# A change to a kernel

A Trainium2 kernel in raw Bass. Each change is traced through the code before it is run; then its result is given, and at the end why.

## The inputs

From the reference program:

~~~python
kernel_name = 'mk_decoder_preln_d2_seqx_r4_f2d535'
~~~

The reference program's inputs, by name, type and shape:

~~~text
x: float32 [8, 256, 256]
ctx_1024: float32 [8, 256, 256]
mask_SxS2_ik0: int32 [256, 256]
L0_attn_W_Q: float32 [256, 1024]
L0_attn_b_Q: float32 [1024]
L0_attn_W_K: float32 [256, 256]
L0_attn_b_K: float32 [256]
L0_attn_W_V: float32 [256, 256]
L0_attn_b_V: float32 [256]
L0_attn_sink_scalars: float32 [64]
L0_attn_v_nulls: float32 [4, 256]
L0_attn_W_O: float32 [4, 256, 256]
L0_attn_W_O_bias: float32 [4, 256]
L0_xattn_Wq: float32 [256, 256]
L0_xattn_bq: float32 [256]
L0_xattn_Wk: float32 [256, 256]
L0_xattn_bk: float32 [256]
L0_xattn_Wv: float32 [256, 256]
L0_xattn_bv: float32 [256]
L0_xattn_scale: float32 [1, 1, 256]
L0_ffn_Wq: float32 [16, 64, 256]
L0_ffn_Wk: float32 [16, 64, 256]
L0_ffn_Wv: float32 [8, 64, 256]
L0_ffn_Ws: float32 [16, 8, 256]
L0_ffn_Wd: float32 [16, 8, 256]
L0_ffn_Wo: float32 [8, 256, 64]
L1_attn_context: float32 [2, 512, 192]
L1_attn_Wq: float32 [256, 1024]
L1_attn_Wk: float32 [192, 1024]
L1_attn_Wv: float32 [192, 1024]
L1_attn_Wout: float32 [1024, 256]
L1_attn_bout: float32 [256]
L1_xattn_w_q: float32 [256, 1024]
L1_xattn_w_k: float32 [256, 1024]
L1_xattn_w_v: float32 [256, 1024]
L1_xattn_out_w: float32 [256, 1024]
L1_xattn_out_b: float32 [256]
L1_ffn_w_in: float32 [1024, 256]
L1_ffn_w_out: float32 [256, 512]
L1_ffn_w1: float32 [1024, 256]
L1_ffn_w2: float32 [8, 256, 512]
L1_ffn_wg: float32 [2, 256]
L1_ffn_we: float32 [8, 256]
L1_ffn_gb: float32 [2]
L1_ffn_eb: float32 [8]
~~~

## The kernel

This version passes the check below. Parts that the changes do not touch are left out, as marked.

~~~python
from contextlib import ExitStack
import itertools
import math
import numpy as np
import concourse.bass as bass
from concourse import mybir
F32 = mybir.dt.float32
I32 = mybir.dt.int32
F32R = mybir.dt.float32r
ALU = mybir.AluOpType
ACT = mybir.ActivationFunctionType
AX = mybir.AxisListType
# ... lines 13 to 18 left out
class Scope:
# ... lines 20 to 23 left out
    def sb(self, name, shape, dtype=F32):
        return self.stack.enter_context(self.nc.sbuf_tensor(f"{self.prefix}_{name}", shape, dtype))
    def sem(self, name):
        handle = Scope.semaphores.enter_context(self.nc.semaphore(f"{self.prefix}_{name}"))
# ... lines 28 to 31 left out
class Steps:
    def __init__(self, eng, sem, base=0, per=None):
        self.eng, self.sem, self.base, self.per, self.n = eng, sem, base, per, 0
# ... lines 35 to 37 left out
    def wait(self):
        self.eng.wait_ge(self.sem, self.base + self.n)
    def link(self, instruction):
        self.did(instruction)
        self.wait()
    def end(self):
        assert self.per is None or self.n == self.per, (self.n, self.per)
def alone(eng, sem, value, passed):
    eng.wait_ge(sem, value)
# ... lines 47 to 51 left out
HERE, AHEAD, OLD = "new", "ahead", "old"
def wait(eng, sem, value):
    if not isinstance(value, int) or value > 0:
        eng.wait_ge(sem, value)
def wait_alone(eng, sem, value, passed):
    if not isinstance(value, int) or value > 0:
        alone(eng, sem, value, passed)
# ... lines 59 to 65 left out
def units(b, lag, new, old, count=16):
# ... lines 67 to 78 left out
def normalise(nc, norm, x_all, xnT_all, ident, psum, loads, loaded):
    with ExitStack() as stack:
        run = norm.runs
        norm.runs += 1
# ... lines 83 to 92 left out
        variance_ready, std_ready = norm.variance_ready, norm.std_ready
        normalised, transposed, copied = norm.normalised, norm.transposed, norm.copied
        block = stack.enter_context(nc.Block())
        @block.sync
        def _(sp):
# ... lines 98 to 100 left out
        def _(dve):
            step = Steps(dve, norm.own, run * (TILES + 3))
# ... lines 103 to 105 left out
            step.wait()
# ... lines 107 to 119 left out
        def _(pe):
# ... lines 121 to 128 left out
        def _(act):
            act.wait_ge(variance_ready, run + 1)
            act.activation(std[:], mean_var[:, :, 1], ACT.Sqrt, bias=eps[:, 0:1]).then_inc(std_ready, 1)
            with act.Fori(0, B) as b:
                for t in range(TT):
                    act.wait_ge(transposed[t], b0 + b + 1)
                    act.activation(xnT_all[:, bass.ds(b, 1), :, t * P:(t + 1) * P], psT[:, t, 0:CC, :],
                                   ACT.Copy).then_inc(copied[t], 1)
BR, NH, DH = 4, 16, 16
PAIRS_OF_HEADS, QUADS, SLOTS = NH // 2, NH // 4, 3
PAIR_RING = 4
COLS = T + P
VCOLS = 32
# ... lines 142 to 162 stand in the diff
    place = i if when == HERE else 4 + i if kind == "k" else 6 + i
    return b * ROTATED + 6 + place
def quad_at(b, at, new, old):
    if at >= 0:
        return (at, b * QUADS + at) if new else None
    return (QUADS + at, b * QUADS + at) if old else None
def attention0(nc, norm, x_all, xnT_all, ident, psum, a):
    with ExitStack() as stack:
# ... lines 171 to 192 left out
        v1 = s.sb("v1", [P, TT, NH, VCOLS])
        e = s.sb("e", [P, SLOTS, 1024])
        w = s.sb("w", [P, PAIR_RING, 2, BR, COLS])
        sumT = s.sb("sumT", [P, 2, BR * T])
        ctx = s.sb("ctx", [P, BR * TT, NH, DH + 1])
        total = s.sb("total", [P, BR * TT, NH])
# ... lines 199 to 206 stand in the diff
        rot_made, v_taken, norm_taken, turn_taken, out_taken = (
            s.sem(n) for n in ("rot_made", "v_taken", "norm_taken", "turn_taken", "out_taken"))
        rotated, ksq_ready, ln_k, knorm_ready, knormed, kheads_ready = (
            s.sem(n) for n in ("rotated", "ksq_ready", "ln_k", "knorm_ready", "knormed", "kheads_ready"))
        scored, exp_done, ln_done, capped, silu_done, weights_done, summed, sums_taken = (
            s.sem(n) for n in ("scored", "exp_done", "ln_done", "capped", "silu_done", "weights_done", "summed",
                               "sums_taken"))
        regrouped, regroup_taken = s.sem("regrouped"), s.sem("regroup_taken")
# ... lines 215 to 225 left out
        normalise(nc, norm, x_all, xnT_all, ident, psum, loads, loaded)
        block = stack.enter_context(nc.Block())
        @block.sync
        def _(sp):
# ... lines 230 to 233 left out
        def _(pe):
            pe.wait_ge(loaded, 16 * len(loads))
            def score_slot(bb, step, x):
                n, g = bb * PAIRS_OF_HEADS + step, step // 4
                if x == 0 and step % 4 == 0:
                    pe.wait_ge(kheads_ready, bb * 2 + g + 1)
                    pe.wait_ge(rotated, bb * ROTATED + 6 + 4 * g)
                if not isinstance(n, int) or n > 0:
                    pe.wait_ge(capped, (n - 1) * SLOTS + x + 1)
# ... lines 243 to 251 left out
                else:
                    for h in range(2):
                        pe.matmul(psum[:, 4 + h, :], kT_half[rows[h], step % 2, g, P:T], qT[rows[h], g, :, P:T],
                                  start=True, stop=False)
                    for h in range(2):
# ... lines 257 to 272 stand in the diff
                ins.then_inc(summed, 1)
# ... lines 274 to 289 stand in the diff
                        for v, weights in enumerate((wk, wks) if kind == "k" else (wq, wqs)):
                            for c in range(CC):
# ... lines 292 to 298 stand in the diff
                            for c in range(CC):
# ... lines 300 to 319 stand in the diff
                        for k in range(4):
                            lo = 8 * (4 * (i % 2) + k)
# ... lines 322 to 350 stand in the diff
            act.preload_act_table_set("natural_log_exp_and_others")
            act.wait_ge(consts, 1)
# ... lines 353 to 362 stand in the diff
                        if new:
                            act.wait_ge(scored, n + 1)
# ... lines 365 to 373 stand in the diff
                            act.activation(ksq[:], ksq[:], ACT.Exp, scale=-0.5, bias=ln_quarter[:, 0:1]).then_inc(knorm_ready, 1)
                        quad = quad_at(b, step // 2 - 1, new, old) if (step % 2, x) == (0, 0) else None
                        if quad:
                            k, n = quad
                            act.wait_ge(capped, (n * 2 + 2) * SLOTS)
                            for pair in range(2):
# ... lines 380 to 386 stand in the diff
            pool.wait_ge(consts, 1)
            def head_rows(g):
                for odd in range(2):
# ... lines 390 to 392 left out
            def body(b, new, ahead, old):
                exists = {HERE: new, AHEAD: ahead, OLD: old}
                per_batch = PAIRS_OF_HEADS * SLOTS
                for step, x in itertools.product(range(PAIRS_OF_HEADS), range(EVEN_POINTS)):
                    if new and (step, x) == (0, 0):
# ... lines 398 to 404 stand in the diff
                            r = rotations(b, kind, i, when)
                            out = kT[:, i, :] if kind == "k" else qT[:, g, i, :]
                            alone(pool, rot_made, r + 1, passed)
                            if kind == "k":
                                wait_alone(pool, kheads_ready, b * 2 + 2, passed)
                            else:
                                wait_alone(pool, scored, (b * 2 + (1 if when == AHEAD else 0)) * per_batch // 2, passed)
# ... lines 412 to 418 left out
                        if kind == "regroup" and i % 2:
                            bb = b if when == HERE else b - 1
# ... lines 421 to 423 left out
                            alone(pool, regroup_taken, bb * REGROUPS + i + 1, passed)
# ... lines 425 to 432 left out
                            alone(pool, inverted, n4 + 1, passed)
                            for t in range(TT):
                                inv = total[:].rearrange("p (r t) h -> p r t h", t=TT)[:, :, t, heads]
# ... lines 436 to 442 stand in the diff
                        alone(pool, knormed, b + 2, passed)
                        head_rows(0)
                    if old and (step, x) == (5, 0):
# ... lines 446 to 449 left out
        def _(dve):
# ... lines 451 to 454 left out
            step.did(dve.memset(v1[:, :, :, DH + 1:VCOLS], 0.0))
# ... lines 456 to 459 left out
            step.did(dve.tensor_scalar(sinks_eps[:], by_head, 1e-6 * SILU_SCALE, None, ALU.add))
            step.did(dve.tensor_tensor(vnull[:], vnull[:], by_head.unsqueeze(3).to_broadcast([P, BR, NH, DH]), ALU.mult))
            step.link(dve.tensor_tensor(bo[:, 0:2, :], bo[:, 0:2, :], bo[:, 2:4, :], ALU.add))
# ... lines 463 to 470 stand in the diff
                    ps = spare.rearrange("p (v t) -> p v t", v=2)
                    dve.wait_ge(projected, r + 1)
                    wait(dve, rotated, r - 1)
# ... lines 474 to 476 left out
                    ins.then_inc(rot_made, 1)
                elif kind == "v":
                    dve.wait_ge(v_done, bb + 1)
                    wait(dve, summed, b * QUADS * 2)
                    for t in range(TT):
                        ins = dve.tensor_tensor(v1[:, t, :, 0:DH], spare[:, t * D:(t + 1) * D].rearrange("p (h d) -> p h d", d=DH),
                                                bv[:].rearrange("p (h d) -> p h d", d=DH), ALU.add)
                    ins.then_inc(v_taken, 1)
                elif kind == "norm":
                    dve.wait_ge(norm_done, bb + 1)
                    dve.tensor_scalar(ksq[:].rearrange("p g t -> p (g t)"), spare, 1e-6, None, ALU.max).then_inc(norm_taken, 1)
                elif kind == "regroup":
                    bb = b if when == HERE else b - 1
                    q4 = i // 2
                    heads = slice(4 * q4, 4 * q4 + 4)
                    dve.wait_ge(regrouped, bb * REGROUPS + i + 1)
                    wait(dve, null_added, bb * 4)
                    dve.tensor_copy(ctx[:, 4 * (i % 2):4 * (i % 2) + 4, heads, :],
                                    spare.rearrange("p (a h d) -> p a h d", a=4, h=4)[:, :, :, 0:DH + 1])\
                       .then_inc(regroup_taken, 1)
                    if i % 2:
                        n4 = bb * 4 + q4
                        dve.wait_ge(regroup_taken, bb * REGROUPS + i + 1)
                        wait(dve, ctx_ready, bb * 4)
# ... lines 501 to 508 left out
                elif kind == "out":
                    dve.wait_ge(out_done, b)
                    dve.wait_ge(x_biased, b)
# ... lines 512 to 523 stand in the diff
                dve.wait_ge(silu_done, n * 4 + head + 1)
                for r in range(BR):
                    part = w[:, (2 * k + pair) % PAIR_RING, h, r, :]
                    col = r * NH + 4 * k + pair + 2 * h
                    ins = dve.scalar_tensor_tensor(part, part, sinks[:, col:col + 1], part, ALU.is_ge, ALU.mult)
                if head == 3:
                    ins.then_inc(weights_done, 1)
            def cap(b, step, x):
                n = (b * PAIRS_OF_HEADS + step) * SLOTS + x
                if x == 0 and step % 2 == 0:
                    wait(dve, summed, (b * QUADS + step // 2 - 1) * 2)
# ... lines 535 to 542 left out
                    by_branch = lambda z: z.rearrange("p (n t) -> p n t", n=2 * BR)
                    ins = dve.scalar_tensor_tensor(wu[:, :, :, T:COLS].rearrange("p h r t -> p (h r) t"),
                                                   by_branch(e[:, x, :]), CAP, by_branch(psS[x]), ALU.min, ALU.max)
                ins.then_inc(capped, 1)
# ... lines 547 to 564 stand in the diff
HEADS_IN_CHUNK = P // (D // XH)
def linear_attention(nc, norm, x_all, xnT_all, ident, psum, a):
    with ExitStack() as stack:
        s = Scope(nc, stack, "x0")
# ... lines 569 to 589 left out
        q_turned, qT_ready, out_ready, out_taken = (s.sem(n) for n in ("q_turned", "qT_ready", "out_ready", "out_taken"))
# ... lines 591 to 595 left out
        normalise(nc, norm, x_all, xnT_all, ident, psum, loads, loaded)
        block = stack.enter_context(nc.Block())
        @block.sync
        def _(sp):
# ... lines 600 to 605 left out
        def _(pe):
            pe.wait_ge(loaded, 16 * len(loads))
            with pe.Fori(0, B) as b:
                pe.wait_ge(x_here, b * 16 + 16)
                pe.wait_ge(ctx_here, b * 16 + 16)
                pe.wait_ge(out_taken, b)
# ... lines 612 to 636 left out
        def _(act):
# ... lines 638 to 643 left out
            with act.Fori(0, B) as b:
# ... lines 645 to 656 left out
                act.activation(qT[:], psum[:, 4, :].rearrange("p (c t) -> p c t", c=CC), ACT.Copy).then_inc(qT_ready, 1)
        @block.vector
        def _(dve):
# ... lines 660 to 666 left out
            with dve.Fori(0, B) as b:
                step = Steps(dve, own_dve, b * 9, 9)
                step.wait()
                dve.wait_ge(out_taken, b)
# ... lines 671 to 712 left out
                dve.tensor_tensor(x_b, x_b, o[:], ALU.add).then_inc(out_taken, 1)
                step.end()
def scores_softmax_value_order(units):
    for u in range(units + 2):
        if u < units:
            yield "scores", u
        if 1 <= u <= units:
            yield "turn", u - 1
# ... lines 721 to 745 left out
SW_BEFORE = {0: [("qk", 4, HERE, 5), ("gate", 0, AHEAD, 6)],
             1: [("qk", 5, HERE, 5), ("mix", 1, HERE, 7), ("mix", 2, HERE, 6)],
             2: [("qk", 6, HERE, 5), ("spread", 0, HERE, 6)],
             3: [("regather", 0, OLD, 7), ("regather", 1, OLD, 5), ("regather", 2, OLD, 6)],
             4: [("u", 0, OLD, 6), ("spread", 2, HERE, 7)],
             5: [("u", 1, OLD, 6), ("spread", 3, HERE, 7)],
             6: [("out", 0, OLD, 6), ("pv", 1, AHEAD, 7)],
             7: [("qk", 2, AHEAD, 5), ("qk", 3, AHEAD, 6)]}
SW_BETWEEN = {0: [("mix", 0, HERE, 7)],
              1: [("mix", 3, HERE, 7)],
              2: [("spread", 1, HERE, 7), ("pv", 0, AHEAD, 6)],
              3: [("regather", 3, OLD, 7), ("qk", 7, HERE, 5)],
              4: [("qk", 0, AHEAD, 5)],
              5: [("qk", 1, AHEAD, 5)]}
def last_in_banks(new, ahead, old):
    exists = {HERE: new, AHEAD: ahead, OLD: old}
    last = {}
    for p in range(SPAIRS):
        for kind, i, when, bank in SW_BEFORE.get(p, []) + SW_BETWEEN.get(p, []):
            if exists[when]:
                last[bank] = kind, i, when
# ... lines 767 to 781 left out
def switch_attention(nc, norm, x_all, xnT_all, ident, psum, a, ended):
    with ExitStack() as stack:
# ... lines 784 to 793 left out
        normalise(nc, norm, x_all, xnT_all, ident, psum, loads, loaded)
# ... lines 795 to 817 left out
        qk_ready, qk_taken, mixed, mixed_taken, spread, v_taken = (
            s.sem(n) for n in ("qk_ready", "qk_taken", "mixed", "mixed_taken", "spread", "v_taken"))
        scored, max_ready, exp_done, inverted, scaled, turned, turned_taken, summed, attn_taken = (
            s.sem(n) for n in ("scored", "max_ready", "exp_done", "inverted", "scaled", "turned", "turned_taken",
                               "summed", "attn_taken"))
        regathered, regather_taken, u_ready, uT_taken, out_ready, out_taken = (
            s.sem(n) for n in ("regathered", "regather_taken", "u_ready", "uT_taken", "out_ready", "out_taken"))
# ... lines 825 to 827 left out
        batch_of = {HERE: 0, AHEAD: 1, OLD: -1}
        READS = 16 * (GROUP + 1)
        @block.sync
        def _(sp):
            sp.dma_start(xnT[:], xnT_all[:, 0]).then_inc(x_here, 16)
            def body(b, more):
                rows = bass.ds(b * T, T)
                sp.wait_ge(chosen, b + 1)
                wait(sp, mixed, b * MIXES)
# ... lines 837 to 849 left out
                wait(sp, u_ready, b * TT)
# ... lines 851 to 858 left out
        def _(pool):
# ... lines 860 to 863 left out
            def body(b, new, ahead, old):
# ... lines 865 to 876 left out
        def _(pe):
            pe.wait_ge(loaded, 16 * len(loads))
            taken = {"qk": (qk_taken, QK_ITEMS), "gate": (gates_taken, 1), "pv": (pv_taken, TT), "mix": (mixed_taken, MIXES),
                     "spread": (v_taken, SPREADS), "regather": (regather_taken, REGATHERS), "u": (uT_taken, TT),
                     "out": (out_taken, 1)}
            free = {}
            def beside_pair(b, kind, i, when, bank):
                bb = b + batch_of[when]
                if bank in free:
                    pe.wait_ge(*free[bank])
                sem, per = taken[kind]
                free[bank] = sem, bb * per + i + 1
# ... lines 889 to 946 left out
            def body(b, new, ahead, old):
                exists = {HERE: new, AHEAD: ahead, OLD: old}
                free.clear()
                if new or old:
                    before = (False, True, False) if not old else (True, new, not ahead)
                    for bank, (kind, i, when) in last_in_banks(*before).items():
                        sem, per = taken[kind]
                        free[bank] = sem, (b - 1 + batch_of[when]) * per + i + 1
                turning, valuing = list(units(b, 2, new, old, SPAIRS)), list(units(b, 3, new, old, SPAIRS))
                for p in range(SPAIRS):
                    n = b * SPAIRS + p
                    if new:
                        if p % 2 == 0:
                            pe.wait_ge(qk_taken, b * QK_ITEMS + p + 2)
                        wait(pe, exp_done, n)
# ... lines 962 to 970 left out
                    if turning[p]:
                        k, n = turning[p]
                        pe.wait_ge(scaled, n + 1)
                        wait(pe, turned_taken, n)
# ... lines 975 to 984 left out
                    if valuing[p]:
                        k, n = valuing[p]
                        if k % 2 == 0:
                            pe.wait_ge(v_taken, (b if p >= 3 else b - 1) * SPREADS + k // 2 + 1)
                        pe.wait_ge(turned_taken, n + 1)
                        wait(pe, attn_taken, n)
# ... lines 991 to 994 left out
                        ins.then_inc(summed, 1)
            over_batches(pe, body)
        @block.scalar
        def _(act):
            def body(b, new, ahead, old):
                exists = {HERE: new, AHEAD: ahead, OLD: old}
                turning = list(units(b, 2, new, old, SPAIRS))
                for p in range(SPAIRS):
                    n = b * SPAIRS + p
                    def take(kind, i, when, bank):
                        bb = b + batch_of[when]
                        if kind == "qk":
                            act.wait_ge(qk_ready, bb * QK_ITEMS + i + 1)
                            m = i // 2
                            act.activation((qT, kT)[i % 2][:, 2 * m:2 * m + 2, :],
                                           psum[:, bank, :].rearrange("p (j t) -> p j t", j=2),
                                           ACT.Copy, scale=(SDH ** -0.5 if i % 2 == 0 else 1.0)).then_inc(qk_taken, 1)
                        elif kind == "pv":
                            act.wait_ge(pv_ready, bb * TT + i + 1)
                            wait(act, stored, bb * 48)
                            act.activation(pv[:, i, :], psum[:, bank, :], ACT.Copy).then_inc(pv_taken, 1)
                    if new:
                        act.wait_ge(max_ready, n + 1)
                        wait(act, turned, n + 1 - WRING)
# ... lines 1019 to 1026 left out
                    if ahead and p == 1:
                        act.wait_ge(gates_taken, b + 2)
                        wait(act, chosen, b + 1)
                        act.activation(sig[:], gate[:].rearrange("p g e -> p (g e)").rearrange("p (t n) -> p t n", t=TT)[:, :, 0:SG],
                                       ACT.Exp, scale=-1.0).then_inc(sig_ready, 1)
                    if turning[p]:
                        k, n = turning[p]
                        act.wait_ge(turned, n + 1)
                        wait(act, summed, n - 1)
                        act.activation(turned_w[:, k % 2].rearrange("p h j t -> p h (j t)"), psum[:, T0:T0 + 2, :],
                                       ACT.Copy).then_inc(turned_taken, 1)
# ... lines 1038 to 1042 left out
        def _(dve):
            dve.wait_ge(loaded, 16 * len(loads))
            STEPS = TOP2_STEPS + 2
            def body(b, new, ahead, old):
                exists = {HERE: new, AHEAD: ahead, OLD: old}
                inverting, finishing = list(units(b, 1, new, old, SPAIRS)), list(units(b, 3, new, old, SPAIRS))
                choose = Steps(dve, own_gates, (b + 1) * STEPS, STEPS)
                def take(kind, i, when, bank):
                    bb = b + batch_of[when]
                    here = psum[:, bank, :]
                    if kind == "gate":
                        dve.wait_ge(gated, bb + 1)
                        wait(dve, sig_ready, bb)
# ... lines 1056 to 1061 left out
                    elif kind == "spread":
                        dve.wait_ge(spread, bb * SPREADS + i + 1)
                        dve.tensor_copy(v[:, :, 4 * i:4 * i + 4, :].rearrange("p t h d -> p h t d"),
                                        here.rearrange("p (h t d) -> p h t d", h=4, t=TT)).then_inc(v_taken, 1)
# ... lines 1066 to 1073 left out
                    elif kind == "out":
                        dve.wait_ge(out_ready, bb + 1)
                        x_b = x_all[:, bass.ds(bb * TT, TT), :]
                        dve.tensor_tensor(x_b, here.rearrange("p (t d) -> p t d", t=TT), x_b, ALU.add).then_inc(out_taken, 1)
                for p in range(SPAIRS):
# ... lines 1079 to 1095 left out
                    if ahead and p == 3:
# ... lines 1097 to 1100 left out
                        wait(dve, stored, (b + 1) * 48)
# ... lines 1102 to 1109 left out
                    if finishing[p]:
                        k, n = finishing[p]
                        dve.wait_ge(summed, n + 1)
# ... lines 1113 to 1127 left out
def take_turned_output(act, psum, oT, turned, turned_taken, b):
    for n in range(4):
        act.wait_ge(turned, b * 4 + n + 1)
        act.activation(oT[:, n // 2, 4 * (n % 2):4 * (n % 2) + 4, :], psum[:, n, :].rearrange("p (k n) -> p k n", n=P),
                       ACT.Copy).then_inc(turned_taken, 1)
# ... lines 1133 to 1136 left out
def attention1(nc, norm, x_all, xnT_all, ident, psum, a):
    with ExitStack() as stack:
# ... lines 1139 to 1157 left out
        summed, head_taken, own = s.sem("summed"), s.sem("head_taken"), s.sem("own")
        o_turned, o_turned_taken, out_ready, out_taken = (
            s.sem(n) for n in ("o_turned", "o_turned_taken", "out_ready", "out_taken"))
# ... lines 1161 to 1173 left out
        def _(sp):
# ... lines 1175 to 1178 left out
        def _(pe):
# ... lines 1180 to 1196 left out
            with pe.Fori(0, B) as b:
                S0 = b * U
                pe.wait_ge(x_here, b * 16 + 16)
                pe.wait_ge(out_taken, b)
# ... lines 1201 to 1209 left out
                for what, k in scores_softmax_value_order(U):
# ... lines 1211 to 1230 left out
                    else:
# ... lines 1232 to 1238 left out
                        ins.then_inc(summed, 1)
# ... lines 1240 to 1245 left out
        def _(act):
            for n in [*range(KP), *range(KP, len(parts), 2)]:
                act.wait_ge(kv_ready, n + 1)
                act.activation(part_of(kT[0] if n < KP else v, n), psum[:, n % 8, :], ACT.Copy).then_inc(kv_act, 1)
            with act.Fori(0, B) as b:
                S0 = b * U
                for m in range(AH // 2):
                    act.wait_ge(q_ready, b * 4 + m + 1)
                    act.activation(qT[0][:, 2 * m:2 * m + 2, :], psum[:, 6 + m % 2, :].rearrange("p (j t) -> p j t", j=2),
                                   ACT.Copy, scale=SHARPEN * AD ** -0.5).then_inc(q_high, 1)
# ... lines 1256 to 1261 left out
                def take_half(k):
                    act.wait_ge(turned, 2 * (S0 + k) + 2)
                    if k >= 2:
                        act.wait_ge(summed, S0 + k - 1)
                    act.activation(turned_w[:, k % 2, HALF:KEYS], psum[:, 5, :], ACT.Copy).then_inc(half_taken[1], 1)
# ... lines 1267 to 1273 left out
        def _(dve):
# ... lines 1275 to 1281 left out
            with dve.Fori(0, B) as b:
                step = Steps(dve, own, b * (U + 1), U + 1)
                S0 = b * U
                dve.wait_ge(out_taken, b)
# ... lines 1286 to 1296 left out
                def take_half(k):
                    dve.wait_ge(turned, 2 * (S0 + k) + 1)
                    if k >= 2:
                        dve.wait_ge(summed, S0 + k - 1)
                    dve.tensor_copy(turned_w[:, k % 2, 0:HALF], psum[:, 4, :]).then_inc(half_taken[0], 1)
                def take_head(k):
# ... lines 1303 to 1305 left out
                    dve.wait_ge(summed, S0 + k + 1)
# ... lines 1307 to 1317 left out
                step.wait()
                dve.wait_ge(out_ready, b + 1)
                dve.tensor_tensor(x_b, psum[:, 4, :].rearrange("p (t d) -> p t d", t=TT), x_b, ALU.add).then_inc(out_taken, 1)
# ... lines 1321 to 1328 left out
def cross_attention1(nc, norm, x_all, xnT_all, ident, psum, a):
    with ExitStack() as stack:
# ... lines 1331 to 1347 left out
        qk_ready, qk_high, qk_taken, v_ready, v_taken = (
            s.sem(n) for n in ("qk_ready", "qk_high", "qk_taken", "v_ready", "v_taken"))
        scored, maxed, max_ready, exp_done, inverted, scaled, turned, turned_taken, summed, oT_ready = (
            s.sem(n) for n in ("scored", "maxed", "max_ready", "exp_done", "inverted", "scaled", "turned",
                               "turned_taken", "summed", "oT_ready"))
        x_biased, out_ready, out_taken, pool_passed = (
            s.sem(n) for n in ("x_biased", "out_ready", "out_taken", "pool_passed"))
# ... lines 1355 to 1366 left out
        def _(sp):
# ... lines 1368 to 1372 left out
        def _(pe):
            pe.wait_ge(loaded, 16 * len(loads))
            def beside_pair(b, kind, i, when, new, ahead, old):
                bb = b + batch_of[when]
                if kind == "qk":
                    wait(pe, qk_taken, bb * QK + i - 1)
                    if i == 2 and old:
                        wait(pe, out_taken, b * OUT)
                    if i == 3 and new:
                        wait(pe, v_taken, b * V + 4)
# ... lines 1383 to 1389 left out
                elif kind == "v":
                    t, half = i % 2, i // 2
                    if i == 0:
                        pe.wait_ge(ctx_here, bb * 16 + 16)
                        wait(pe, v_taken, bb * V - 1)
                    elif i == 1:
                        pe.wait_ge(v_taken, bb * V + 1)
                    elif i == 2:
                        pe.wait_ge(v_taken, bb * V + 2)
                        if old:
                            pe.wait_ge(out_taken, (bb - 1) * OUT + 1)
                    else:
                        pe.wait_ge(qk_taken, (bb + 1) * QK + 2 if ahead else B * QK)
# ... lines 1403 to 1406 left out
                else:
                    if i == 0:
                        pe.wait_ge(oT_ready, bb * PAIRS + PAIRS)
                        pe.wait_ge(v_taken, b * V + 2 if new else B * V)
                    else:
                        pe.wait_ge(qk_taken, (b + 1) * QK + 1 if ahead else B * QK)
# ... lines 1413 to 1416 left out
            def body(b, new, ahead, old):
                exists = {HERE: new, AHEAD: ahead, OLD: old}
                turning, valuing = list(units(b, 2, new, old, PAIRS)), list(units(b, 3, new, old, PAIRS))
                for p in range(PAIRS):
                    n = b * PAIRS + p
                    if new:
                        if p % 2 == 0:
                            pe.wait_ge(qk_taken, b * QK + p + 2)
                        wait(pe, maxed, n)
# ... lines 1426 to 1460 left out
        def _(act):
            def body(b, new, ahead, old):
                exists = {HERE: new, AHEAD: ahead, OLD: old}
# ... lines 1464 to 1489 left out
        def _(pool):
# ... lines 1491 to 1508 left out
        def _(dve):
# ... lines 1510 to 1513 left out
            def body(b, new, ahead, old):
                exists = {HERE: new, AHEAD: ahead, OLD: old}
# ... lines 1516 to 1560 left out
def experts(nc, norm, x_all, xnT_all, ident, psum, a):
    with ExitStack() as stack:
# ... lines 1563 to 1574 left out
        half = lambda n: tuple(w[:, n * KH // 2:(n + 1) * KH // 2, :] for w in out_pairs[1])
# ... lines 1576 to 1601 left out
        NR = NE // 2 + 1
        @block.sync
        def _(sp):
# ... lines 1605 to 1610 left out
        def _(pe):
            pe.wait_ge(loaded, 16 * len(loads))
            with pe.Fori(0, B) as b:
# ... lines 1614 to 1620 left out
                for n in range(NHID):
                    j = n % KH
                    w = hid_pairs[n // KH]
                    bank = psum[:, 4 + n % 3, :]
# ... lines 1625 to 1653 left out
        def _(act):
# ... lines 1655 to 1676 left out
        def _(dve):
# ... lines 1678 to 1681 left out
            with dve.Fori(0, B) as b:
# ... lines 1683 to 1728 left out
                for t in range(TT):
                    R0 = (b * TT + t) * NR
                    x_t = x_all[:, bass.ds(b * TT + t, 1), :].rearrange("p a d -> p (a d)")
                    for r in range(NR):
                        bank = psum[:, (t * NR + r) % 4, :]
# ... lines 1734 to 1749 left out
def build(nc, inputs, out):
    with ExitStack() as stack:
# ... lines 1752 to 1756 left out
        psum = stack.enter_context(nc.psum_tensor("psum", [P, 8, 512], F32))
        x_loaded, stored = s.sem("x_loaded"), s.sem("stored")
        norm = Norm(Scope(nc, stack, "ln"))
        with nc.Block() as block:
            @block.sync
            def _(sp):
# ... lines 1763 to 1780 left out
        with nc.Block() as block:
            @block.sync
            def _(sp):
# ... lines 1784 to 1796 left out
    half = DH // 2
# ... lines 1798 to 1839 left out
def kernel(**inputs):
# ... lines 1841 to 1844 left out
    for name, value in _layouts({k: np.asarray(v) for k, v in inputs.items()}).items():
        value = np.ascontiguousarray(value)
# ... lines 1847 to 1851 left out
~~~

## The check

Each version is built for the chip and then run in the instruction-level simulator with its race detector on. The run must end, and the outputs must be finite and agree with the reference within bounds. A version can fail by a data race, a semaphore race, a deadlock, NaN or inf, wrong values, a read of memory that it has not written, or a refusal by the build. The simulator fills memory that was never written with NaN and refuses most reads of bytes that still belong to an earlier tile.

## Change 1, to the kernel above

~~~diff
--- before.py
+++ after.py
@@ -142,21 +142,21 @@
 SILU_SCALE = math.pi / math.sqrt(3.0)
 CAP = 44.0
 FUTURE = -1e30
-EVEN_POINTS, ODD_POINTS = 7, 3
-SENT = {(0, 0): ("q", 0, HERE), (0, 1): ("q", 1, HERE), (0, 2): ("q", 2, HERE), (0, 3): ("q", 3, HERE),
-        (0, 4): ("regroup", 4, OLD), (0, 5): ("regroup", 5, OLD), (0, 6): ("k", 0, AHEAD), (1, 1): ("k", 1, AHEAD),
-        (2, 0): ("v", 0, HERE), (2, 1): ("regroup", 6, OLD), (2, 2): ("regroup", 7, OLD), (2, 3): ("norm", 0, AHEAD),
-        (2, 4): ("q", 0, AHEAD), (2, 5): ("q", 1, AHEAD), (4, 0): ("q", 2, AHEAD), (4, 1): ("q", 3, AHEAD),
-        (4, 2): ("turn", 0, OLD), (4, 5): ("turn", 1, OLD), (4, 6): ("turn", 2, OLD), (5, 0): ("turn", 3, OLD),
-        (6, 0): ("out", 0, OLD), (6, 4): ("regroup", 0, HERE), (6, 5): ("regroup", 1, HERE), (6, 6): ("regroup", 2, HERE),
-        (7, 1): ("regroup", 3, HERE)}
-TAKEN = {(0, 1): ("q", 0, HERE), (0, 2): ("q", 1, HERE), (0, 3): ("q", 2, HERE), (0, 4): ("q", 3, HERE),
-         (0, 5): ("regroup", 4, OLD), (0, 6): ("regroup", 5, OLD), (1, 0): ("k", 0, AHEAD), (1, 2): ("k", 1, AHEAD),
-         (2, 1): ("v", 0, HERE), (2, 2): ("regroup", 6, OLD), (2, 3): ("regroup", 7, OLD), (2, 4): ("norm", 0, AHEAD),
-         (2, 5): ("q", 0, AHEAD), (2, 6): ("q", 1, AHEAD), (4, 1): ("q", 2, AHEAD), (4, 2): ("q", 3, AHEAD),
-         (6, 4): ("out", 0, OLD), (6, 5): ("regroup", 0, HERE), (6, 6): ("regroup", 1, HERE), (7, 0): ("regroup", 2, HERE),
-         (7, 2): ("regroup", 3, HERE)}
-TURNS_TAKEN = {(4, 1): 0, (4, 2): 1, (5, 0): 2, (5, 1): 3}
+SENT = {0: [("regroup", 3, OLD, 7), ("q", 0, HERE, 6), ("q", 1, HERE, 7), ("q", 2, HERE, 6), ("q", 3, HERE, 7)],
+        2: [("k", 0, AHEAD, 6), ("k", 1, AHEAD, 7), ("v", 0, HERE, 6), ("regroup", 6, OLD, 7)],
+        4: [("turn", 0, OLD, 6), ("turn", 1, OLD, 7), ("turn", 2, OLD, 6), ("turn", 3, OLD, 7), ("regroup", 0, HERE, 6)],
+        6: [("out", 0, OLD, 6), ("regroup", 1, HERE, 7), ("q", 2, AHEAD, 6)]}
+SENT_LATE = {0: ("regroup", 4, OLD, 6), 1: ("regroup", 5, OLD, 7), 2: ("regroup", 7, OLD, 6), 3: ("norm", 0, AHEAD, 7),
+             4: ("q", 0, AHEAD, 7), 5: ("q", 1, AHEAD, 6), 6: ("q", 3, AHEAD, 7), 7: ("regroup", 2, HERE, 6)}
+SUM_BANKS = {1: (7, 6), 3: (7, 6), 5: (6, 7), 7: (6, 7)}
+EVEN_POINTS, ODD_POINTS = 6, 3
+TAKEN = {(0, 0): ("regroup", 2, OLD, 6), (0, 1): ("regroup", 3, OLD, 7), (0, 2): ("q", 0, HERE, 6), (0, 3): ("q", 1, HERE, 7),
+         (0, 4): ("q", 2, HERE, 6), (0, 5): ("q", 3, HERE, 7), (1, 0): ("regroup", 4, OLD, 6),
+         (2, 0): ("regroup", 5, OLD, 7), (2, 1): ("k", 0, AHEAD, 6), (2, 2): ("k", 1, AHEAD, 7), (2, 3): ("v", 0, HERE, 6),
+         (2, 4): ("regroup", 6, OLD, 7), (3, 0): ("regroup", 7, OLD, 6),
+         (4, 0): ("norm", 0, AHEAD, 7), (4, 4): ("regroup", 0, HERE, 6), (5, 0): ("q", 0, AHEAD, 7),
+         (6, 0): ("q", 1, AHEAD, 6), (6, 3): ("out", 0, OLD, 6), (6, 4): ("regroup", 1, HERE, 7), (6, 5): ("q", 2, AHEAD, 6),
+         (7, 0): ("q", 3, AHEAD, 7)}
 REGROUPS = 8
 ROTATED = 2 + 2 * BR
 def rotations(b, kind, i, when):
@@ -199,8 +199,6 @@
         ctxn = s.sb("ctxn", [P, TT, BR * NH, DH])
         ctxT = s.sb("ctxT", [P, TT, 8, P])
         psS = [psum[:, 2 * x:2 * x + 2, :].rearrange("p k n -> p (k n)") for x in range(SLOTS)]
-        psO = psum[:, 6, :]
-        spare = psum[:, 7, :]
         loaded, v_x_here = s.sem("loaded"), s.sem("v_x_here")
         projected, v_done, norm_done, turn_done, out_done = (
             s.sem(n) for n in ("projected", "v_done", "norm_done", "turn_done", "out_done"))
@@ -257,16 +255,19 @@
                         ins = pe.matmul(psum[:, 4 + h, :].rearrange("p (r t) -> p r t", r=BR), ident_r[:],
                                         future[:].unsqueeze(1).to_broadcast([P, BR, P]), start=False, stop=True)
                 ins.then_inc(scored, 1)
-            def sum_half(b, quad, half):
+            free = {}
+            def sum_half(b, quad, half, bank):
                 k, n = quad
                 if k == 0 and half == 0:
                     pe.wait_ge(v_taken, b + 1)
                 pe.wait_ge(weights_done, n + 1)
-                wait(pe, sums_taken, 2 * n + half)
+                if bank in free:
+                    pe.wait_ge(*free[bank])
+                free[bank] = sums_taken, 2 * n + half + 1
                 for tile in range(TT):
                     for h4 in range(4):
                         branches = w[:, (2 * k + h4 % 2) % PAIR_RING, h4 // 2, 2 * half:2 * half + 2, :]
-                        out = psO[VCOLS * h4:VCOLS * h4 + VCOLS, :].rearrange("p (r t) -> p r t", r=2)
+                        out = psum[VCOLS * h4:VCOLS * h4 + VCOLS, bank, :].rearrange("p (r t) -> p r t", r=2)
                         cols, to = (slice(0, T), out) if tile == 0 else (slice(T, COLS), out[:, :, P:T])
                         ins = pe.matmul(to, v1[:, tile, 4 * k + h4, :], branches[:, :, cols], start=(tile == 0),
                                         stop=(tile == TT - 1))
@@ -274,16 +275,20 @@
             def body(b, new, ahead, old):
                 exists = {HERE: new, AHEAD: ahead, OLD: old}
                 of = {HERE: b, AHEAD: b + 1, OLD: b - 1}
-                spare_free = []
-                if new and not old:
-                    spare_free = [(rot_made, b * ROTATED + 6)]
-                elif old:
-                    spare_free = [(regroup_taken, (b - 1) * REGROUPS + 4)]
-                def pass_through_spare(kind, i, when):
-                    nonlocal spare_free
+                free.clear()
+                if old:
+                    free.update({6: (regroup_taken, (b - 1) * REGROUPS + 3), 7: (sums_taken, ((b - 1) * QUADS + 2) * 2 + 2)})
+                elif new:
+                    free.update({6: (rot_made, b * ROTATED + 5), 7: (rot_made, b * ROTATED + 6)})
+                def send(kind, i, when, bank):
                     bb = of[when]
-                    for sem, value in spare_free:
-                        wait(pe, sem, value)
+                    spare = psum[:, bank, :]
+                    if bank in free:
+                        pe.wait_ge(*free[bank])
+                    free[bank] = {"q": (rot_made, rotations(b, kind, i, when) + 1), "k": (rot_made, rotations(b, kind, i, when) + 1),
+                                  "v": (v_taken, bb + 1), "norm": (norm_taken, bb + 1),
+                                  "regroup": (regroup_taken, bb * REGROUPS + i + 1), "turn": (turn_taken, bb * 4 + i + 1),
+                                  "out": (out_taken, bb + 1)}[kind]
                     if kind in "qk":
                         g = 0 if when == AHEAD else 1
                         lo = i * P if kind == "k" else (2 * i + g) * P
@@ -292,7 +297,6 @@
                                 ins = pe.matmul(spare[:, v * T:(v + 1) * T], weights[:, c, lo:lo + P],
                                                 xnT_all[:, bass.ds(bb, 1), c, :], start=(c == 0), stop=(c == CC - 1))
                         ins.then_inc(projected, 1)
-                        spare_free = [(rot_made, rotations(b, kind, i, when) + 1)]
                     elif kind == "v":
                         pe.wait_ge(v_x_here, bb * 16 + 16)
                         for t in range(TT):
@@ -300,20 +304,17 @@
                                 ins = pe.matmul(spare[:, t * D:(t + 1) * D], xnT[:, c, t * P:(t + 1) * P], wv[:, c, :],
                                                 start=(c == 0), stop=(c == CC - 1))
                         ins.then_inc(v_done, 1)
-                        spare_free = [(v_taken, bb + 1)]
                     elif kind == "norm":
                         pe.wait_ge(ksq_ready, bb + 1)
                         for g in range(CC):
                             ins = pe.matmul(spare[:, g * T:(g + 1) * T], same_head[:], ksq[:, g, :], start=True, stop=True)
                         ins.then_inc(norm_done, 1)
-                        spare_free = [(norm_taken, bb + 1)]
                     elif kind == "regroup":
                         pe.wait_ge(sums_taken, (bb * QUADS + i // 2) * 2 + i % 2 + 1)
                         for k in range(4):
                             lo = i % 2 * 512 + k * P
                             ins = pe.transpose(spare[:, k * P:(k + 1) * P], sumT[:, i // 2 % 2, lo:lo + P], ident[:])
                         ins.then_inc(regrouped, 1)
-                        spare_free = [(regroup_taken, bb * REGROUPS + i + 1)]
                     elif kind == "turn":
                         if i == 0:
                             pe.wait_ge(ctx_ready, bb * 4 + 4)
@@ -322,29 +323,26 @@
                             ins = pe.transpose(spare[:, k * P:(k + 1) * P],
                                                ctxn[:, i // 2, lo:lo + 8, :].rearrange("p h d -> p (h d)"), ident[:])
                         ins.then_inc(turn_done, 1)
-                        spare_free = [(turn_taken, bb * 4 + i + 1)]
                     else:
+                        pe.wait_ge(turn_taken, bb * 4 + 4)
                         for t in range(TT):
                             for k in range(8):
                                 ins = pe.matmul(spare[:, t * D:(t + 1) * D], ctxT[:, t, k, :], wo[:, k, :],
                                                 start=(k == 0), stop=(k == 7))
                         ins.then_inc(out_done, 1)
-                        spare_free = [(out_taken, bb + 1)]
                 for step in range(PAIRS_OF_HEADS):
                     quad = quad_at(b, (step - 3) // 2, new, old) if step % 2 else None
-                    for point in range(ODD_POINTS if step % 2 else EVEN_POINTS):
-                        if step % 2:
-                            x = point
-                            if quad and point < 2:
-                                sum_half(b, quad, point)
-                        else:
-                            x = {0: 0, 5: 1, 6: 2}.get(point)
-                        if x is not None and step < PAIRS_OF_HEADS - 1 and new:
+                    for x in range(SLOTS):
+                        if x < 2 and quad:
+                            sum_half(b, quad, x, SUM_BANKS[step][x])
+                        if step < PAIRS_OF_HEADS - 1 and new:
                             score_slot(b, step + 1, x)
-                        elif x is not None and step == PAIRS_OF_HEADS - 1 and ahead:
+                        elif step == PAIRS_OF_HEADS - 1 and ahead:
                             score_slot(b + 1, 0, x)
-                        if (step, point) in SENT and exists[SENT[step, point][2]]:
-                            pass_through_spare(*SENT[step, point])
+                        items = SENT.get(step, []) if x == 0 else [SENT_LATE[step]] if x == 1 else []
+                        for kind, i, when, bank in items:
+                            if exists[when]:
+                                send(kind, i, when, bank)
             over_batches(pe, body)
         @block.scalar
         def _(act):
@@ -353,10 +351,19 @@
             def body(b, new, ahead, old):
                 exists = {HERE: new, AHEAD: ahead, OLD: old}
                 def take_turned(i):
+                    spare = psum[:, 6 + i % 2, :]
                     act.wait_ge(turn_done, (b - 1) * 4 + i + 1)
                     wait(act, out_done, b - 1)
                     act.activation(ctxT[:, i // 2, 4 * (i % 2):4 * (i % 2) + 4, :],
                                    spare.rearrange("p (k n) -> p k n", k=4), ACT.Copy).then_inc(turn_taken, 1)
+                def take_sums(quad, half):
+                    if quad:
+                        k, n = quad
+                        act.wait_ge(summed, 2 * n + half + 1)
+                        if half == 0:
+                            wait(act, regrouped, (n - 1) * 2)
+                        act.activation(sumT[:, k % 2, half * 512:(half + 1) * 512], psum[:, SUM_BANKS[(2 * k + 3) % 8][half], :],
+                                       ACT.Copy).then_inc(sums_taken, 1)
                 for step in range(PAIRS_OF_HEADS):
                     for x in range(SLOTS):
                         n = (b * PAIRS_OF_HEADS + step) * SLOTS + x
@@ -365,9 +372,12 @@
                             act.activation(e[:, x, :], psS[x], ACT.Exp).then_inc(exp_done, 1)
                             act.wait_ge(exp_done, n + 1)
                             act.activation(e[:, x, :], e[:, x, :], ACT.Ln, bias=1.0).then_inc(ln_done, 1)
-                        if old and (step, x) in TURNS_TAKEN:
-                            take_turned(TURNS_TAKEN[step, x])
-                        if ahead and (step, x) == (3, 0):
+                        if step % 2 == 0 and x == 0:
+                            take_sums(quad_at(b, step // 2 - 2, new, old), 1)
+                        if old and (step, x) == (4, 1):
+                            take_turned(2)
+                            take_turned(3)
+                        if ahead and (step, x) == (4, 2):
                             act.wait_ge(norm_taken, b + 2)
                             act.activation(ksq[:], ksq[:], ACT.Ln).then_inc(ln_k, 1)
                             act.wait_ge(ln_k, b + 2)
@@ -380,7 +390,13 @@
                                 for h in range(2):
                                     wu = w[:, (2 * k + pair) % PAIR_RING, h].rearrange("p r t -> p (r t)")
                                     act.activation(wu, wu, ACT.Silu, scale=SILU_SCALE).then_inc(silu_done, 1)
+                        if old and (step, x) == (4, 0):
+                            take_turned(0)
+                            take_turned(1)
+                        if quad:
                             act.preload_act_table_set("natural_log_exp_and_others")
+                        if step % 2 and x == 2:
+                            take_sums(quad_at(b, (step - 3) // 2, new, old), 0)
             over_batches(act, body)
         @block.gpsimd
         def _(pool):
@@ -398,7 +414,7 @@
                         wait_alone(pool, scored, b * per_batch, passed)
                         alone(pool, knormed, b + 1, passed)
                         head_rows(1)
-                    kind, i, when = TAKEN.get((step, x), ("none", 0, HERE))
+                    kind, i, when, _ = TAKEN.get((step, x), ("none", 0, HERE, 0))
                     if exists[when]:
                         if kind in "qk":
                             g = 0 if when == AHEAD else 1
@@ -436,7 +452,7 @@
                                 ins = pool.tensor_tensor(c4[:, t, :, heads, :], c4[:, t, :, heads, :],
                                                          inv.unsqueeze(3).to_broadcast([P, BR, 4, DH]), ALU.mult)
                             ins.then_inc(ctx_ready, 1)
-                    if ahead and (step, x) == (3, 0):
+                    if ahead and (step, x) == (4, 5):
                         alone(pool, knorm_ready, b + 2, passed)
                         pool.tensor_tensor(kT[:], kT[:], ksq[:], ALU.mult).then_inc(knormed, 1)
                         wait_alone(pool, scored, (b * 2 + 1) * per_batch // 2, passed)
@@ -463,8 +479,9 @@
             step.link(dve.tensor_tensor(bo[:, 0, :], bo[:, 0, :], bo[:, 1, :], ALU.add))
             dve.tensor_scalar(bo[:, 0, :], bo[:, 0, :], 1.0 / BR, None, ALU.mult).then_inc(consts, 1)
             dve.wait_ge(consts, 1)
-            def take_from_spare(b, kind, i, when):
+            def take_from_spare(b, kind, i, when, bank):
                 bb = b + 1 if when == AHEAD else b
+                spare = psum[:, bank, :]
                 if kind in "qk":
                     r = rotations(b, kind, i, when)
                     bias, col = (bk, i) if kind == "k" else (bq, 2 * i + (0 if when == AHEAD else 1))
@@ -512,12 +529,6 @@
                     x_b = x_all[:, bass.ds((b - 1) * TT, TT), :]
                     dve.scalar_tensor_tensor(x_b, spare.rearrange("p (t d) -> p t d", t=TT), 1.0 / BR, x_b,
                                              ALU.mult, ALU.add).then_inc(out_taken, 1)
-            def take_sums(quad, half):
-                k, n = quad
-                dve.wait_ge(summed, 2 * n + half + 1)
-                if half == 0:
-                    wait(dve, regrouped, (n - 1) * 2)
-                dve.tensor_copy(sumT[:, k % 2, half * 512:(half + 1) * 512], psO).then_inc(sums_taken, 1)
             def threshold(quad, head):
                 k, n = quad
                 pair, h = head // 2, head % 2
@@ -547,18 +558,17 @@
             def body(b, new, ahead, old):
                 exists = {HERE: new, AHEAD: ahead, OLD: old}
                 for step in range(PAIRS_OF_HEADS):
-                    summed_quad = quad_at(b, (step - 3) // 2, new, old) if step % 2 else None
                     silu_quad = quad_at(b, step // 2 - 1, new, old) if step % 2 == 0 else None
                     for point in range(ODD_POINTS if step % 2 else EVEN_POINTS):
-                        x = point if step % 2 else {0: 0, 5: 1, 6: 2}.get(point)
+                        x = point if step % 2 else {0: 0, 4: 1, 5: 2}.get(point)
                         if x is not None and new:
                             cap(b, step, x)
-                        if silu_quad and 1 <= point <= 4:
+                        if silu_quad and 1 <= point <= 3:
                             threshold(silu_quad, point - 1)
-                        if summed_quad and point < 2:
-                            take_sums(summed_quad, point)
                         if (step, point) in TAKEN and exists[TAKEN[step, point][2]]:
                             take_from_spare(b, *TAKEN[step, point])
+                    if silu_quad:
+                        threshold(silu_quad, 3)
             over_batches(dve, body)
 FOCUS_EPS = 1e-6
 XH = 16
~~~

### Trace

1. The diff, hunk by hunk.
 - Tables: `SENT`, `SENT_LATE`, `SUM_BANKS` and `TAKEN` now carry a bank, 6 or 7. `EVEN_POINTS` goes 7 to 6, and `TURNS_TAKEN` goes.
 - `psO` and `spare` are removed.
 - PE: `sum_half` takes a bank. `spare_free` becomes the dict `free`, with a new start state per body. `out` gains a `turn_taken` wait. The step loop is rewritten.
 - ACT: `take_sums` arrives from DVE, turned output is read from bank `6 + i % 2`, and the norm exp moves to (4,2).
 - Pool: `TAKEN` unpacks four fields, and the knorm multiply moves to (4,5).
 - DVE: a bank argument, `take_sums` removed, head 3 thresholded after the points.

2. Names. Are `spare` and `psO` still bound everywhere? `send`, `take_turned` and `take_from_spare` each bind `spare` locally; `sum_half` indexes `psum[..., bank, :]`. `quad` on ACT is set for every (step, x). Printed uses close.

3. PE order in a middle batch, by bank.
 - Step 0: regroup3 OLD 7, q0 6, q1 7, q2 6, q3 7, regroup4 6.
 - Step 1: sum quad 3 half 0 in 7, half 1 in 6, regroup5 7.
 - Step 2: k0 6, k1 7, v 6, regroup6 7, regroup7 6.
 - Step 3: sum quad 0 in 7 then 6, norm 7.
 - Step 4: turns 6, 7, 6, 7, regroup0 6, q0 AHEAD 7.
 - Step 5: sum quad 1 in 6 then 7, q1 6.
 - Step 6: out 6, regroup1 7, q2 6, q3 7.
 - Step 7: sum quad 2 in 6 then 7, regroup2 6.
 Every `TAKEN` bank equals its sender's bank, regroup2 included: sent HERE in 6, taken at (0,0) OLD from 6.

4. Does `free` name the true last reader when a body begins? With `old`, bank 6 waits `regroup_taken` (b-1)*8+3, which is regroup2; bank 7 waits `sums_taken` ((b-1)*4+2)*2+2, quad 2 half 1. Both match step 7 above. With `new` and no `old`, b=0: q2 AHEAD of the prologue has r = -10+6+8 = 4, count 5, bank 6; q3 has count 6, bank 7. Both match. Inside a body each use overwrites its bank's entry, so absent items are harmless. A PE write into a bank being read is excluded.

5. Do the counts of `sums_taken` fit ACT's order? Half 0 is taken at (odd,2), half 1 at the next (even,0). At step 3, k=0 and `SUM_BANKS[3][0]`=7; at step 4, `quad_at(b, 0)` half 1 gives bank 6. At step 1, k=3 and (2*3+3)%8=1 gives 7; at step 2, index -1 gives bank 6. At step 7, k=2 gives 6; at next step 0, index -2 gives quad 2, n=4b-2, bank 7. The sequence 2n+1, 2n+2 rises on one engine only, so no second incrementer can meet a wait.

6. `sumT[:, k % 2]` reuse. Half 0 of n waits `regrouped` (n-1)*2, covering quad n-2. For quad 2, n=4b+2, the value is 8b+2: regroup0 and regroup1 HERE, both sent by PE step 6; ACT waits at (7,2). For quad 0 the value 8b-2 reaches regroup5, PE step 1, before ACT (3,2). For quad 1 the value 8b reaches regroup7, PE step 2. None needs a later PE instruction.

7. Deadlock in steps 0 and 1? PE's q2 needs q0's `rot_made`, DVE (0,2); q3 needs (0,3). DVE thresholds of quad 3 there need `silu_done` from ACT (0,0), which first takes quad 2 half 1, summed in PE step 7. Sum half 1 in bank 6 needs regroup4 taken at (1,0), and `cap(1,0)` needs a score PE issued before. Regroup5 in bank 7 needs ACT (1,2), whose score came in PE step 0. No cycle.

8. Steps 2 and 3. k0 needs ACT (2,0) half 1; k1 needs DVE (2,0). v needs k0 taken at (2,1), after `threshold(quad,0)`, which needs ACT (2,0) silu, whose `capped` count ended in step 1. `v_taken` waits `summed` b*8, PE step 1, so `v1` is free. Step 3 sums need head 3's threshold, at the end of DVE step 2, before any step 3 cap. Norm in bank 7 needs ACT (3,2), scored in PE step 2. Closed.

9. Step 4 is densest. turn0 in 6 needs quad 0 half 1, ACT (4,0), issued before silu. turn1 in 7 needs norm taken at DVE (4,0). turn2 and turn3 need ACT's `take_turned(0)` and `(1)`, still at (4,0). regroup0 needs turn2 taken at (4,1), and ACT's exp there uses a score from PE step 3. turn0's `ctx_ready` comes from Pool's (3,0), with no dependence on step 4. ACT (4,2) waits `norm_taken` b+2, from DVE (4,0). Pool's (4,5) follows that, and x runs to 5, so the point exists. The cycle candidate dissolves.

10. Steps 5 to 7. q0 AHEAD is taken at (5,0), so sum half 1 in bank 7 may run. out in 6 needs q1 at (6,0) and `turn_taken` bb*4+4 from ACT (4,1); this replaces the ordering that the old single spare gave. regroup1 in 7 needs ACT (6,0). q2 needs out taken at (6,3); q3 needs (6,4). At step 7, `score_slot(b + 1, 0, 0)` needs all six AHEAD rotations, the last from DVE and Pool (7,0), whose `cap(7,0)` was scored in step 6. The sums there need (6,5) and (7,0).

11. Removed DVE order: `cap` waits `summed` before reusing `w`, still printed. The `w` ring at step 4 needs quad 0 summed, PE step 3. The later kT multiply precedes q0's rotation on Pool, and `head_rows(0)` waits `scored` b*24+12, done by PE step 2.

12. Prologue and epilogue. Prologue: k0 6, k1 7, norm 7, q0 7, q1 6, q2 6, q3 7, `free` starting empty; all taken in the same order. Epilogue: regroup3 to 7, quad 3, turns and out only; `quad_at` gives None for others.

13. Legality and tables. ACT may read PSUM, and the sum writes all 128 partitions and 512 columns, so the copy meets no unwritten word. The Trainium skill ("ScalarE: Activation LUTs") states copy sits in every table set, so turned copies between silu and the preload are sound. The norm's Ln and Exp at (4,2) follow the preload.

14. PSUM collision. The Trainium skill ("PSUM — Partial Sum Buffer") makes the hazard per bank and quadrant. In banks 6 and 7 ACT and DVE meet only with a PE item between them, gated both ways: by `free` before the write and by its done semaphore before the read.

15. Forecast: no fault found. The riskiest access is ACT's read of the sums in banks shared with DVE items; `free[bank] = sums_taken, 2 * n + half + 1` closes it. Some risk stays in the lines left out.

Verdict before the run: it passes the check (chance of passing: 88 in 100).

### Result

The version passed the check. It also gave the right result on a Trainium2 chip.

## Why change 1 passed

A near version failed with a data race:

~~~text
RaceCondition: Single-core race (core 0)
READ(a0_ctxT) without proper synchronization with prior op WRITE(a0_ctxT) which is Activation instruction #641, but this READ is only synchronized with Activation instructions through #640.
Prior Instruction I-2143 : ACT Activation wait:S[a0_out_done]>=7 out=[dt.float32@a0_ctxT_set+1536:[[2048, 128], [1, 512]]] in=[dt.float32@psum_set+3584:[[4096, 128], [1, 512]], 0, 1, 0] func=ActivationFunctionType.Copy  update:S[a0_turn_taken]++1
[cut]
~~~

From that version to this one:

~~~diff
--- before.py
+++ after.py
@@ -325,4 +325,5 @@
                         ins.then_inc(turn_done, 1)
                     else:
+                        pe.wait_ge(turn_taken, bb * 4 + 4)
                         for t in range(TT):
                             for k in range(8):
~~~

The easiest place to break was the `out` product's read of `ctxT`. It goes to bank 6, and `free[6]` holds the count of the last user of bank 6, which need not cover a later user of bank 7. The fourth turned block goes through bank 7 and is copied to `ctxT` by `take_turned(3)`.

In a middle batch `q0` AHEAD takes bank 7 after turn 3, so PE has already waited `turn_taken` to bb*4+4. With `new` but no `ahead`, the step 5 sum in bank 7 does the same. With only `old`, `quad_at` returns None there and nothing is sent AHEAD. The entry for bank 6 is then turn 2, count bb*4+3, and only `pe.wait_ge(turn_taken, bb * 4 + 4)` covers turn 3.

The near version lacks exactly that line. Its message names the ACT copy with `a0_ctxT_set+1536` and `psum_set+3584`. The first is 1024 + 512, the block of i=3, and the second is 7*512, bank 7. The reader is ordered only "through #640", likely turn 2's copy. `S[a0_out_done]>=7` is b-1, so b=8, likely the closing body. The reading matmul itself is not printed.

The rule, that a cross-engine read needs a wait covering every writer, comes from the message and the language's rule on cross-engine waits.

The trace in hindsight. The forecast was right. Step 10 met the deciding line: out needs "`turn_taken` bb*4+4 from ACT (4,1)", replacing the order of the old single spare. It did not say that the data at stake is `ctxT`, nor that the wait matters in the body with only `old`. Step 12 listed that body without tracing turn 3 against `out`. One clause is too wide: step 12 says that in the closing body `quad_at` gives None for all but quad 3, yet on ACT at (0, 0) `quad_at(b, -2)` still returns quad 2, whose half 1 is taken there; PE's sums are limited to quad 3. This does not change the verdict. Step 12 also rests on the left-out `over_batches`, and steps 9 and 11 partly on left-out Pool and DVE lines. The pass settles the doubts about a cycle and about the shared banks in the simulator. The chip run gave the right result, for that run.

To carry over. When one scratch bank is split into two with a free-entry per bank, check each consumer of data that passed through both banks, above all in the last body, where later users of the other bank are absent.
